# A change to a kernel

A Trainium2 kernel in raw Bass for eight cores. Each change is traced through the code before it is run; then its result is given, and at the end why.

## The inputs

From the reference program:

~~~python
kernel_name = 'mk_seq_postln_d1_jaxref_4096_555321'
def setup_inputs(seed: int = 0):
    np.random.seed(seed)
    _w = jnp.asarray
    def _L0_attn_setup():
        import jax, jax.numpy as jnp
        import numpy as np
        BLOCK_H = 32
        BLOCK_W = 32
        N_FEAT = 4096
        K_FEAT = 4096
        key = jax.random.key(seed)
        k1, k2, k3 = jax.random.split(key, 3)
        data = jax.random.normal(k1, (4, 1024, K_FEAT), dtype=jnp.float32)
        weight = jax.random.normal(k2, (N_FEAT, K_FEAT), dtype=jnp.float32) * 0.02
        nb, kb = (N_FEAT // BLOCK_H, K_FEAT // BLOCK_W)
        block_pattern = jax.random.randint(k3, (nb, kb), 0, 2, dtype=jnp.int32)
        mask = jnp.repeat(jnp.repeat(block_pattern, BLOCK_H, axis=0), BLOCK_W, axis=1)
        return {'data': data, 'weight': weight, 'mask': mask}
    _L0_attn_in = _L0_attn_setup()
    def _L0_ffn_setup():
        import jax, jax.numpy as jnp
        import numpy as np
        OUT, IN = (4096, 4096)
        PACKED = (OUT * IN + 1) // 2
        def _dequant_weight(weight_packed, scale, zero_point):
            low = (weight_packed & 15).astype(jnp.float32)
            high = (weight_packed >> 4 & 15).astype(jnp.float32)
            unpacked = jnp.stack([low, high], axis=1).reshape(-1)
            w = unpacked[:OUT * IN].reshape(OUT, IN)
            return (w - zero_point) * scale
        key = jax.random.key(seed)
        k1, k2, k3, k4, k5 = jax.random.split(key, 5)
        x = jax.random.normal(k1, (4, 2048, IN), dtype=jnp.float32)
        weight_packed = jax.random.randint(k2, (PACKED,), 0, 256, dtype=jnp.int32)
        scale = jax.random.uniform(k3, (OUT, 1), dtype=jnp.float32) * 0.01 + 0.0001
        zero_point = jax.random.uniform(k4, (OUT, 1), dtype=jnp.float32) * 8.0
        bias = jax.random.normal(k5, (OUT,), dtype=jnp.float32) * 0.02
        return {'x': x, 'weight_packed': weight_packed, 'scale': scale, 'zero_point': zero_point, 'bias': bias}
    _L0_ffn_in = _L0_ffn_setup()
    _d = {
        "L0_attn_data": _L0_attn_in["data"],
        "L0_attn_weight": _L0_attn_in["weight"],
        "L0_attn_mask": _L0_attn_in["mask"],
        "L0_ffn_weight_packed": _L0_ffn_in["weight_packed"],
        "L0_ffn_scale": _L0_ffn_in["scale"],
        "L0_ffn_zero_point": _L0_ffn_in["zero_point"],
        "L0_ffn_bias": _L0_ffn_in["bias"],
    }
    _x0 = _d["L0_attn_data"]
    _d["L0_attn_data"] = jax.random.normal(jax.random.fold_in(jax.random.key(seed), 1), (2, 4096, 4096), dtype=_x0.dtype)
    del _x0
    return _d
~~~

## The kernel

This version passes the check below.

~~~python
import numpy as np
from contextlib import ExitStack
import concourse.bass as bass
import concourse.mybir as mybir
from concourse.bass_utils import run_bass_kernel_spmd
F32 = mybir.dt.float32
BF16 = mybir.dt.bfloat16
I32 = mybir.dt.int32
AF = mybir.ActivationFunctionType
ALU = mybir.AluOpType
AX = mybir.AxisListType
N_CORES = 8
KAPPA = 0.5 ** 0.5
def build_program(D, SC):
    assert D == 4096 and SC == 1024
    C = 32
    HW = 512
    NV0 = 1
    NCG = 8
    NCH = 8
    nc = bass.Bass("TRN2", target_bir_lowering=False,
                   dynamic_dma_scratch_size=1024)
    t_xk = nc.dram_tensor("xk", [NCG, 128, 4 * SC], F32, kind="ExternalInput")
    t_w0 = nc.dram_tensor("w0", [NCG, 128, 512 * NV0], F32, kind="ExternalInput")
    t_w2 = nc.dram_tensor("w2", [4, 128, 1024], F32, kind="ExternalInput")
    t_w1 = nc.dram_tensor("w1", [C - NV0 - 1, 2, 128, 2048], F32, kind="ExternalInput")
    t_mk = nc.dram_tensor("mk", [C, 2, 128, 2048], I32, kind="ExternalInput")
    t_pk = nc.dram_tensor("pk", [NCH, 8, 64, 2048], I32, kind="ExternalInput")
    t_szb = nc.dram_tensor("szb", [NCH, 3 * HW], F32, kind="ExternalInput")
    t_sh = nc.dram_tensor("sh", [128, 1], I32, kind="ExternalInput")
    t_out = nc.dram_tensor("out", [SC, D], F32, kind="ExternalOutput")
    with ExitStack() as st_:
        E = st_.enter_context
        xbuf = E(nc.sbuf_tensor("xbuf", [128, 2 * C * HW], BF16))
        hbuf = E(nc.sbuf_tensor("hbuf", [128, 2 * C * HW], BF16))
        ring = E(nc.sbuf_tensor("ring", [128, 20480], F32))
        acc = E(nc.sbuf_tensor("acc", [128, 3072], F32))
        ones = E(nc.sbuf_tensor("ones", [128, 128], F32))
        invd = E(nc.sbuf_tensor("invd", [128, 1], F32))
        one1 = E(nc.sbuf_tensor("one1", [128, 1], F32))
        epsk = E(nc.sbuf_tensor("epsk", [128, 1], F32))
        bmr = E(nc.sbuf_tensor("bmr", [128, 2 * 2 * C], F32))
        bm = E(nc.sbuf_tensor("bm", [128, 4 * C], F32))
        shs = E(nc.sbuf_tensor("shs", [128, 1], I32))
        epsc = E(nc.sbuf_tensor("epsc", [128, 1], F32))
        mv1 = E(nc.sbuf_tensor("mv1", [128, 16], F32))
        nv1 = E(nc.sbuf_tensor("nv1", [128, 8], F32))
        rr1 = E(nc.sbuf_tensor("rr1", [128, 8], F32))
        esum = E(nc.sbuf_tensor("esum", [128, 8], F32))
        st2 = E(nc.sbuf_tensor("st2", [128, 128], F32))
        red2 = E(nc.sbuf_tensor("red2", [128, 16], F32))
        mv2 = E(nc.sbuf_tensor("mv2", [128, 16], F32))
        nv2 = E(nc.sbuf_tensor("nv2", [128, 8], F32))
        rr2 = E(nc.sbuf_tensor("rr2", [128, 8], F32))
        nm2 = E(nc.sbuf_tensor("nm2", [128, 8], F32))
        ring_bf = ring.bitcast(BF16)
        ring_i = ring.bitcast(I32)
        hst = hbuf.bitcast(F32)
        x_i = xbuf.bitcast(I32)
        x_f = xbuf.bitcast(F32)
        h_i = hbuf.bitcast(I32)
        ps = [E(nc.psum_tensor("ps%d" % i, [128, HW], F32)) for i in range(8)]
        RB_WM, RB_WR, RB_MR = 0, 32768, 57344
        def f32_at(byte, n):
            return ring[:, byte // 4: byte // 4 + n]
        def i32_at(byte, n):
            return ring_i[:, byte // 4: byte // 4 + n]
        def bf_at(byte, n):
            return ring_bf[:, byte // 2: byte // 2 + n]
        def wm_w(v, c):
            o = 4096 * (v % 4) + 128 * c
            return ring_bf[:, o: o + 128]
        def xt(h, c):
            o = C * HW * h + HW * c
            return xbuf[:, o: o + HW]
        def ht(h, v):
            o = C * HW * h + HW * v
            return hbuf[:, o: o + HW]
        def slab(v):
            return bf_at(RB_WR + 1024 * v, HW) if v < 24 else bf_at(1024 * (v - 24), HW)
        def slab4(k):
            return bf_at(RB_WR + 4096 * k, 4 * HW) if k < 6 else bf_at(4096 * (k - 6), 4 * HW)
        def hct(j, n):
            o = 2 * D * (j // 2) + 2 * HW * n + j % 2
            return bass.AP(xbuf, o, [[2 * C * HW, 128], [2, HW]])
        def x2_cols(j, c0, cn):
            o = 2 * D * (j // 2) + 2 * c0 + j % 2
            return bass.AP(xbuf, o, [[2 * C * HW, 128], [2, cn]])
        def h_tok(h, v, j):
            o = C * HW * h + HW * v + 256 * (j // 2) + j % 2
            return bass.AP(hbuf, o, [[2 * C * HW, 128], [2, 128]])
        def acc_tok(o, j):
            return bass.AP(acc, o + 256 * (j // 2) + j % 2, [[3072, 128], [2, 128]])
        def stg_at(k):
            return 24576 // 4 + 1024 * (k % 2)
        def tmp(t):
            return f32_at(8192 + 2048 * t, HW)
        def fout(j, half):
            b = RB_MR if j % 2 == 0 else 16384
            return f32_at(b + 8192 * half, 2048)
        def out_cols(j, c0, cn):
            return bass.AP(t_out, D * (256 * (j // 2) + j % 2) + c0, [[2 * D, 128], [1, cn]])
        def bcrow(n, r):
            o = 1536 * (n % 2) + HW * r
            return acc[:, o: o + HW]
        def acc_s(h):
            return acc[:, HW * h: HW * (h + 1)]
        def acc_q(h):
            return acc[:, SC + HW * h: SC + HW * (h + 1)]
        def acc_e(h):
            o = 2 * D * h + 3584
            return x_f[:, o: o + HW]
        def acc_e_tok(h, j):
            o = 2 * D * h + 3584 + 256 * (j // 2) + j % 2
            return bass.AP(x_f, o, [[C * HW, 128], [2, 128]])
        def sqb(i):
            return acc[:, 2 * SC + HW * (i % 2): 2 * SC + HW * (i % 2 + 1)]
        def ures(n, j):
            return f32_at(16384 + 2048 * (j % 4), HW) if n < NCH - 1 else tmp(2 + j % 2)
        def tslot(n, j):
            return j % 4 if n < NCH - 1 else j % 2
        def junk(t):
            return bf_at(8192 + 2048 * t, HW)
        def idx(v, h):
            if v < C - 4:
                return 2 * v + h
            return 2 * (C - 4) + 4 * h + (v - (C - 4))
        vh = sorted(((v, h) for v in range(C) for h in range(2)), key=lambda a: idx(*a))
        NWC = NCG + 4 + 2 * (C - NV0 - 1)
        def wchunk(v, j):
            return NCG + j if v == NV0 else NCG + 4 + 2 * (v - NV0 - 1) + j
        def w0_at(g):
            return RB_WR + 2048 * (g % 4)
        def w2_at(j):
            return RB_WR + 8192 + 4096 * j
        def wslot(v, j):
            return (2 * (v - NV0 - 1) + j) % 3
        def wturn(v, j):
            return (2 * (v - NV0 - 1) + j) // 3
        def bank1(v, h):
            return (2 * v + h) % 8
        BANK2 = (2, 4, 6, 1, 5, 7, 0, 3)
        def sem(name):
            return E(nc.semaphore(name))
        q_sh = sem("q_shift")
        q_x = [sem("q_x%d" % i) for i in range(4)]
        q_xl = [sem("q_x_last%d" % i) for i in range(2)]
        q_m = [sem("q_mask%d" % i) for i in range(3)]
        q_w0 = [sem("q_w_beside_x%d" % i) for i in range(4)]
        q_w2 = [sem("q_w_quarter%d" % i) for i in range(4)]
        q_w = [sem("q_w%d" % i) for i in range(3)]
        q_pk = [sem("q_packed%d" % i) for i in range(3)]
        q_bc = [sem("q_rows%d" % i) for i in range(2)]
        q_tr = [sem("q_token_order%d" % i) for i in range(2 * NCH)]
        q_out = [sem("q_out%d" % i) for i in range(4)]
        s_cst = sem("s_constants")
        s_az = sem("s_acc_zeroed")
        s_red = sem("s_mask_reduced")
        s_bm = sem("s_block_mask")
        s_xc = sem("s_x_cast")
        s_rt = sem("s_x_regrouped")
        s_wf = sem("s_w_masked")
        s_g1 = sem("s_gemm1")
        s_ev = sem("s_h_evicted")
        s_sq = sem("s_h_squared")
        s_as = sem("s_acc_sum")
        s_aq = sem("s_acc_squares")
        s_mb = sem("s_mean_bcast")
        s_st = sem("s_stats_columns")
        s_sc = sem("s_stats_scaled")
        s_nv = sem("s_negvar1")
        s_ln = sem("s_logvar1")
        s_r = sem("s_rstd1")
        s_cen = sem("s_h_centered")
        s_ea = sem("s_acc_centered")
        s_em = sem("s_centered_cols")
        s_es = sem("s_centered_sum")
        s_zs = sem("s_zero_scaled")
        s_tp = sem("s_h_blocks_turned")
        s_un = sem("s_unpacked")
        s_cast = sem("s_slab_cast")
        s_slab = sem("s_slab_free")
        s_g2 = sem("s_gemm2")
        s_a, s_b, s_c, s_x2 = sem("s_epi_scaled"), sem("s_epi_zero"), sem("s_epi_res"), sem("s_epi_x2")
        s_q2 = sem("s_squares2")
        s_red2, s_mv2, s_nv2 = sem("s_sums2"), sem("s_means2"), sem("s_negvar2")
        s_ln2, s_r2, s_nm2 = sem("s_logvar2"), sem("s_rstd2"), sem("s_shift2")
        s_fa, s_fv = sem("s_final_scalar"), sem("s_final_vector")
        blk = E(nc.Block())
        @blk.sync
        def _(e):
            def load_mask(i):
                if i >= 3:
                    e.wait_ge(s_red, i - 2)
                e.dma_start(out=i32_at(RB_MR + 8192 * (i % 3), 2048),
                            in_=t_mk.ap()[i // 2, i % 2]).then_inc(q_m[i % 3], 16)
            def load_x(g):
                if g >= 4:
                    e.wait_ge(s_xc, g - 3)
                if g < NCG - 1:
                    e.dma_start(out=hst[:, 4096 * (g % 4): 4096 * (g % 4 + 1)],
                                in_=t_xk.ap()[g]).then_inc(q_x[g % 4], 16)
                else:
                    for k in range(2):
                        o = 4096 * (g % 4) + 2048 * k
                        e.dma_start(out=hst[:, o: o + 2048],
                                    in_=t_xk.ap()[g][:, 2048 * k: 2048 * (k + 1)]
                                    ).then_inc(q_xl[k], 16)
            def load_w0(g):
                if g >= 4:
                    e.wait_ge(s_wf, g - 3)
                e.dma_start(out=f32_at(w0_at(g), 512), in_=t_w0.ap()[g]).then_inc(q_w0[g % 4], 16)
            def load_w_quarter(j):
                e.dma_start(out=f32_at(w2_at(j), 1024), in_=t_w2.ap()[j]).then_inc(q_w2[j], 16)
            def load_w(v, j):
                i = 2 * (v - NV0 - 1) + j
                e.wait_ge(s_wf, (NCG, NCG + 2, NCG + 4)[i] if i < 3 else NCG + 4 + i - 2)
                e.dma_start(out=f32_at(RB_WR + 8192 * (i % 3), 2048),
                            in_=t_w1.ap()[v - NV0 - 1, j]).then_inc(q_w[i % 3], 16)
            def load_rows(n):
                if n < 2:
                    e.wait_ge(s_st, 2)
                    e.wait_ge(s_mb, 2)
                    e.wait_ge(s_aq, 2 * C)
                else:
                    e.wait_ge(s_x2, 8 * (n - 1))
                e.dma_start(out=acc[:, 1536 * (n % 2): 1536 * (n % 2 + 1)],
                            in_=bass.AP(t_szb, 1536 * n, [[0, 128], [1, 1536]])
                            ).then_inc(q_bc[n % 2], 16)
            def move_h(n, h):
                k = 2 * n + h
                e.wait_ge(s_tp, k + 1)
                if n >= 7:
                    e.wait_ge(s_em, h + 1)
                o = stg_at(k)
                for a in range(4):
                    for b in range(4):
                        e.dma_start(
                            out=x_i[32 * b: 32 * b + 32, 2 * D * h: 2 * D * (h + 1)].rearrange(
                                "p (u n a w) -> p u n a w", u=2, n=NCH, a=4)[:, :, n, a, :],
                            in_=ring_i[32 * a: 32 * a + 32, o: o + 1024].rearrange(
                                "p (u b w) -> p u b w", u=2, b=4)[:, :, b, :]
                            ).then_inc(q_tr[k], 16)
            e.dma_start(out=shs[:], in_=t_sh.ap()).then_inc(q_sh, 16)
            for i in range(2 * NV0):
                load_mask(i)
            for g in range(NCG):
                if g == NCG - 1:
                    load_mask(2 * NV0)
                    load_mask(2 * NV0 + 1)
                load_x(g)
                load_w0(g)
            for j in range(4):
                load_w_quarter(j)
            for v in range(NV0 + 1, C):
                load_mask(2 * v)
                load_mask(2 * v + 1)
                load_w(v, 0)
                load_w(v, 1)
            load_rows(0)
            load_rows(1)
            move_h(0, 0)
            move_h(0, 1)
            for n in range(1, NCH):
                if n >= 2:
                    load_rows(n)
                move_h(n, 0)
                move_h(n, 1)
            for j in range(7):
                for half in range(2):
                    e.wait_ge(s_fv if half == 0 else s_fa, j + 1)
                    e.dma_start(out=out_cols(j, 2048 * half, 2048),
                                in_=fout(j, half)).then_inc(q_out[2 * (j % 2) + half], 16)
            for q in range(2):
                e.wait_ge(s_fv, 8 + q)
                e.dma_start(out=out_cols(7, 1024 * q, 1024),
                            in_=fout(7, 0)[:, 1024 * q: 1024 * (q + 1)]).then_inc(q_out[2], 16)
            for i in range(4):
                e.wait_ge(q_out[i], 64 if i < 2 else 80)
        @blk.gpsimd
        def _(e):
            e.memset(acc[:, 0: 2 * SC], 0.0).then_inc(s_az, 1)
            e.wait_ge(s_az, 1)
            def add_stats(i):
                v, h = vh[i]
                e.wait_ge(s_ev, i + 1)
                if v > 0:
                    e.wait_ge(s_as, idx(v - 1, h) + 1)
                e.tensor_tensor(acc_s(h), acc_s(h), ht(h, v), ALU.add).then_inc(s_as, 1)
                e.wait_ge(s_sq, i + 1)
                if v > 0:
                    e.wait_ge(s_aq, idx(v - 1, h) + 1)
                e.tensor_tensor(acc_q(h), acc_q(h), sqb(i), ALU.add).then_inc(s_aq, 1)
            def add_centered(h, v):
                e.wait_ge(s_cen, C * h + v + 1)
                if v == 1:
                    e.wait_ge(s_g1, 60 + 4 * h)
                    e.tensor_tensor(acc_e(h), ht(h, 0), ht(h, 1), ALU.add).then_inc(s_ea, 1)
                else:
                    e.wait_ge(s_ea, (C - 1) * h + v - 1)
                    e.tensor_tensor(acc_e(h), acc_e(h), ht(h, v), ALU.add).then_inc(s_ea, 1)
            def scale_zero(n):
                e.wait_ge(q_bc[n % 2], 16 * (n // 2 + 1))
                e.tensor_tensor(bcrow(n, 1), bcrow(n, 1), bcrow(n, 0), ALU.mult).then_inc(s_zs, 1)
            for i in range(2 * C - 4):
                add_stats(i)
            cuts = (1, 6, 11, 12, C)
            for t in range(4):
                add_stats(2 * C - 4 + t)
                for v in range(cuts[t], cuts[t + 1]):
                    add_centered(0, v)
            scale_zero(0)
            for v in range(1, C):
                add_centered(1, v)
            for n in range(1, NCH):
                scale_zero(n)
        @blk.vector
        def _(e):
            def reduce_mask(i):
                e.wait_ge(q_m[i % 3], 16 * (i // 3 + 1))
                src = i32_at(RB_MR + 8192 * (i % 3), 2048).rearrange("p (b n) -> p b n", b=2)
                e.tensor_reduce(bmr[:, 2 * i: 2 * i + 2], src, AX.X, ALU.add).then_inc(s_red, 1)
                e.wait_ge(s_red, i + 1)
                e.tensor_scalar(bm[:, 2 * i: 2 * i + 2], bmr[:, 2 * i: 2 * i + 2],
                                0.0, None, ALU.is_gt).then_inc(s_bm, 1)
            def cast_x(g):
                e.wait_ge(q_x[g % 4], 16 * (g // 4 + 1))
                dst = bass.AP(xbuf, 4 * g * HW,
                              [[2 * C * HW, 128], [HW, 4], [C * HW, 2], [1, HW]])
                src = hst[:, 4096 * (g % 4): 4096 * (g % 4 + 1)].rearrange(
                    "p (c h s) -> p c h s", h=2, s=HW)
                e.tensor_copy(dst, src).then_inc(s_xc, 1)
            def cast_x_last(k):
                e.wait_ge(q_xl[k], 16)
                dst = bass.AP(xbuf, (4 * (NCG - 1) + 2 * k) * HW,
                              [[2 * C * HW, 128], [HW, 2], [C * HW, 2], [1, HW]])
                o = 4096 * ((NCG - 1) % 4) + 2048 * k
                src = hst[:, o: o + 2048].rearrange("p (c h s) -> p c h s", h=2, s=HW)
                e.tensor_copy(dst, src).then_inc(s_xc, 1)
            def regroup_x(h, q):
                e.wait_ge(s_xc, NCG + 1)
                o = C * HW // 2 * h + 64 * q
                pat = [[C * HW, 128], [1, 64], [HW // 2, C]]
                e.transpose(bass.AP(h_i, o, pat), bass.AP(x_i, o, pat)).then_inc(s_rt, 1)
            def evict(i):
                v, h = vh[i]
                e.wait_ge(s_g1, i + 1)
                e.wait_ge(s_rt, 4 * h + 4)
                e.tensor_tensor(ht(h, v), ps[bank1(v, h)][:, 0:HW], ht(h, v),
                                ALU.add).then_inc(s_ev, 1)
            def unpack(n, k):
                i = 8 * n + k
                e.wait_ge(q_pk[i % 3], 16 * (i // 3 + 1))
                t = i32_at(RB_MR + 8192 * (i % 3), 2048)
                e.tensor_scalar(t, t, shs[:, 0:1], 15, ALU.logical_shift_right,
                                ALU.bitwise_and).then_inc(s_un, 1)
            def center(h, v):
                e.wait_ge(s_mb, h + 1)
                m = ps[3 * h][:, 0:HW]
                if v == 0:
                    e.wait_ge(s_as, 60 + 4 * h)
                    e.wait_ge(s_sq, 60 + 4 * h)
                e.scalar_tensor_tensor(ht(h, v), ht(h, v), KAPPA, m, ALU.mult,
                                       ALU.subtract).then_inc(s_cen, 1)
            def turn_h(n, h):
                k = 2 * n + h
                e.wait_ge(s_cen, C * h + 4 * n + 4)
                if k < 2:
                    e.wait_ge(s_g1, 2 * C)
                else:
                    e.wait_ge(q_tr[k - 2], 256)
                e.transpose(bass.AP(ring_i, stg_at(k), [[20480, 128], [32, 4], [128, 8], [1, 32]]),
                            bass.AP(h_i, C * HW // 2 * h + HW // 2 * 4 * n,
                                    [[C * HW, 128], [256, 4], [32, 8], [1, 32]])
                            ).then_inc(s_tp, 1)
            def stats1(h):
                b = ps[2] if h == 0 else ps[5]
                e.wait_ge(s_st, h + 1)
                e.tensor_copy(mv1[:, 8 * h: 8 * h + 8], b[:, 0:8]).then_inc(s_sc, 1)
                e.wait_ge(s_sc, 3 * h + 1)
                e.tensor_tensor(nv1[:, 4 * h: 4 * h + 4], mv1[:, 8 * h: 8 * h + 4],
                                mv1[:, 8 * h: 8 * h + 4], ALU.mult).then_inc(s_sc, 1)
                e.wait_ge(s_sc, 3 * h + 2)
                e.tensor_tensor(nv1[:, 4 * h: 4 * h + 4], nv1[:, 4 * h: 4 * h + 4],
                                mv1[:, 8 * h + 4: 8 * h + 8], ALU.subtract).then_inc(s_sc, 1)
            def centered_sum(h):
                e.wait_ge(s_em, h + 1)
                b = ps[BANK2[4 * h]]
                e.tensor_copy(esum[:, 4 * h: 4 * h + 4], b[:, 0:4]).then_inc(s_es, 1)
            def epi_scale(n, j):
                i = 8 * n + j
                e.wait_ge(s_g2, i + 1)
                e.wait_ge(q_bc[n % 2], 16 * (n // 2 + 1))
                e.wait_ge(s_r, j // 4 + 1)
                if n == NCH - 1:
                    e.wait_ge(s_q2, 8 * n if j < 2 else i - 1)
                elif i >= 4:
                    e.wait_ge(s_q2, i - 3)
                e.scalar_tensor_tensor(tmp(tslot(n, j)), ps[BANK2[j]][:, 0:HW], rr1[:, j: j + 1],
                                       bcrow(n, 0), ALU.mult, ALU.mult).then_inc(s_a, 1)
            def epi_zero(n, j):
                i = 8 * n + j
                if n == NCH - 1 and j < 2:
                    e.wait_ge(s_q2, 8 * n)
                elif n == NCH - 1:
                    e.wait_ge(s_x2, i - 1)
                elif i >= 4:
                    e.wait_ge(s_x2, i - 3)
                e.wait_ge(s_es, j // 4 + 1)
                e.wait_ge(s_zs, n + 1)
                e.wait_ge(q_tr[2 * n + j // 4], 256)
                e.scalar_tensor_tensor(ures(n, j), bcrow(n, 1), esum[:, j: j + 1], hct(j, n),
                                       ALU.mult, ALU.subtract, reverse1=True).then_inc(s_b, 1)
            def epi_res(n, j):
                e.wait_ge(s_b, 8 * n + j + 1)
                e.wait_ge(s_r, j // 4 + 1)
                e.scalar_tensor_tensor(ures(n, j), ures(n, j), rr1[:, j: j + 1], bcrow(n, 2),
                                       ALU.mult, ALU.add).then_inc(s_c, 1)
            def epi_x2(n, j):
                e.wait_ge(s_a, 8 * n + j + 1)
                e.wait_ge(s_c, 8 * n + j + 1)
                e.scalar_tensor_tensor(hct(j, n), tmp(tslot(n, j)), 1.0, ures(n, j),
                                       ALU.mult, ALU.add,
                                       accum_out=st2[:, 16 * j + n: 16 * j + n + 1]
                                       ).then_inc(s_x2, 1)
            def scale_group(n, g):
                for j in range(4 * g, 4 * g + 4):
                    epi_scale(n, j)
            def residual_group(n, g):
                for j in range(4 * g, 4 * g + 4):
                    epi_zero(n, j)
                for j in range(4 * g, 4 * g + 4):
                    epi_res(n, j)
            def x2_group(n, g):
                for j in range(4 * g, 4 * g + 4):
                    epi_x2(n, j)
            def stats2(j):
                e.wait_ge(s_q2, 8 * 7 + j + 1)
                e.wait_ge(s_x2, 8 * 7 + j + 1)
                e.tensor_reduce(red2[:, 2 * j: 2 * j + 2],
                                st2[:, 16 * j: 16 * j + 16].rearrange("p (k n) -> p k n", k=2),
                                AX.X, ALU.add).then_inc(s_red2, 1)
                e.wait_ge(s_red2, j + 1)
                e.tensor_scalar(mv2[:, 2 * j: 2 * j + 2], red2[:, 2 * j: 2 * j + 2],
                                -1.0 / D, None, ALU.mult).then_inc(s_mv2, 1)
                e.wait_ge(s_mv2, j + 1)
                e.scalar_tensor_tensor(nv2[:, j: j + 1], mv2[:, 2 * j: 2 * j + 1],
                                       mv2[:, 2 * j: 2 * j + 1], mv2[:, 2 * j + 1: 2 * j + 2],
                                       ALU.mult, ALU.add).then_inc(s_nv2, 1)
            def finish_cols(j, c0, cn):
                e.wait_ge(s_r2, j + 1)
                if j == 0:
                    e.wait_ge(s_cast, 64)
                if j >= 2:
                    e.wait_ge(q_out[2 * (j % 2)], 16 * (j // 2))
                e.tensor_scalar(fout(j, 0)[:, c0: c0 + cn], x2_cols(j, c0, cn),
                                mv2[:, 2 * j: 2 * j + 1], rr2[:, j: j + 1],
                                ALU.add, ALU.mult).then_inc(s_fv, 1)
            e.memset(ones[:], KAPPA / D).then_inc(s_cst, 1)
            e.memset(invd[:], 1.0 / D).then_inc(s_cst, 1)
            e.memset(one1[:], 1.0).then_inc(s_cst, 1)
            e.memset(epsk[:], 1e-5 * KAPPA * KAPPA).then_inc(s_cst, 1)
            e.memset(epsc[:], 1e-5).then_inc(s_cst, 1)
            for i in range(2 * NV0):
                reduce_mask(i)
            for g in range(NCG):
                if g == NCG - 1:
                    reduce_mask(2)
                    reduce_mask(3)
                    cast_x_last(0)
                    cast_x_last(1)
                else:
                    cast_x(g)
            regroup_x(0, 0)
            regroup_x(0, 1)
            reduce_mask(4)
            reduce_mask(5)
            regroup_x(0, 2)
            regroup_x(0, 3)
            reduce_mask(6)
            reduce_mask(7)
            evict(0)
            regroup_x(1, 0)
            regroup_x(1, 1)
            reduce_mask(8)
            reduce_mask(9)
            regroup_x(1, 2)
            regroup_x(1, 3)
            evict(1)
            reduce_mask(10)
            reduce_mask(11)
            evict(2)
            evict(3)
            evict(4)
            evict(5)
            for u in range(1, C - 4):
                if u > 2:
                    evict(2 * u)
                if u + 5 < C:
                    reduce_mask(2 * (u + 5))
                if u > 2:
                    evict(2 * u + 1)
                if u + 5 < C:
                    reduce_mask(2 * (u + 5) + 1)
            e.wait_ge(q_sh, 16)
            evict(56)
            evict(57)
            unpack(0, 0)
            evict(58)
            unpack(0, 1)
            unpack(0, 2)
            evict(59)
            unpack(0, 3)
            unpack(0, 4)
            unpack(0, 5)
            evict(60)
            for v in range(9):
                center(0, v)
            evict(61)
            unpack(0, 6)
            unpack(0, 7)
            for v in range(9, 18):
                center(0, v)
            evict(62)
            stats1(0)
            for v in range(18, 27):
                center(0, v)
            evict(63)
            for v in range(27, C):
                center(0, v)
            for v in range(C):
                if v == 16:
                    stats1(1)
                center(1, v)
            turn_h(0, 0)
            turn_h(0, 1)
            for n in range(NCH - 1):
                if n > 0:
                    scale_group(n - 1, 1)
                if n == 1:
                    centered_sum(1)
                    residual_group(0, 1)
                    x2_group(0, 1)
                unpack(n + 1, 0)
                unpack(n + 1, 1)
                unpack(n + 1, 2)
                if n > 1:
                    x2_group(n - 1, 1)
                if n > 0:
                    residual_group(n, 0)
                scale_group(n, 0)
                unpack(n + 1, 3)
                if n == 0:
                    centered_sum(0)
                    residual_group(0, 0)
                unpack(n + 1, 4)
                x2_group(n, 0)
                turn_h(n + 1, 0)
                turn_h(n + 1, 1)
                if n > 0:
                    residual_group(n, 1)
                unpack(n + 1, 5)
                unpack(n + 1, 6)
                unpack(n + 1, 7)
            n = NCH - 1
            scale_group(n - 1, 1)
            x2_group(n - 1, 1)
            epi_zero(n, 0)
            epi_res(n, 0)
            for j in range(8):
                epi_scale(n, j)
                epi_x2(n, j)
                if j < 7:
                    epi_zero(n, j + 1)
                stats2(j)
                if j < 7:
                    epi_res(n, j + 1)
                    finish_cols(j, 0, 2048)
            finish_cols(7, 0, 1024)
            finish_cols(7, 1024, 1024)
        @blk.scalar
        def _(e):
            def mask_w0(cg):
                e.wait_ge(q_w0[cg % 4], 16 * (cg // 4 + 1))
                e.wait_ge(s_bm, 2)
                for b in range(4):
                    src = f32_at(w0_at(cg) + 512 * b, 128).rearrange("p (c n) -> p c n", n=32)
                    dst = bass.AP(ring_bf, 512 * cg + 32 * b, [[40960, 128], [128, 4], [1, 32]])
                    i = e.mul(dst, src, bm[:, b: b + 1])
                i.then_inc(s_wf, 1)
            def mask_quarter(j):
                e.wait_ge(s_bm, 4)
                e.wait_ge(q_w2[j], 16)
                for b in range(4):
                    src = f32_at(w2_at(j) + 1024 * b, 256).rearrange("p (c n) -> p c n", n=32)
                    dst = bass.AP(ring_bf, 4096 + 1024 * j + 32 * b, [[40960, 128], [128, 8], [1, 32]])
                    i = e.mul(dst, src, bm[:, 4 + b: 5 + b])
                i.then_inc(s_wf, 1)
            def mask_w(v):
                if v >= 4:
                    e.wait_ge(s_g1, 2 * (v - 4) + 2)
                e.wait_ge(s_bm, 2 * v + 2)
                for j in range(2):
                    s = wslot(v, j)
                    e.wait_ge(q_w[s], 16 * (wturn(v, j) + 1))
                    for b in range(4):
                        src = f32_at(RB_WR + 8192 * s + 2048 * b, 512
                                     ).rearrange("p (c n) -> p c n", n=32)
                        dst = bass.AP(ring_bf, 4096 * (v % 4) + 2048 * j + 32 * b,
                                      [[40960, 128], [128, 16], [1, 32]])
                        i = e.mul(dst, src, bm[:, 4 * v + b: 4 * v + b + 1])
                    i.then_inc(s_wf, 1)
            def square(i):
                v, h = vh[i]
                e.wait_ge(s_ev, i + 1)
                if i >= 2:
                    e.wait_ge(s_aq, i - 1)
                e.activation(sqb(i), ht(h, v), AF.Square).then_inc(s_sq, 1)
            def load_packed(i):
                if i < 3:
                    e.wait_ge(s_red, 2 * C)
                else:
                    e.wait_ge(s_cast, i - 2)
                e.dma_start(out=i32_at(RB_MR + 8192 * (i % 3), 2048),
                            in_=bass.AP(t_pk, i * 64 * 2048,
                                        [[2048, 64], [0, 2], [1, 2048]])
                            ).then_inc(q_pk[i % 3], 16)
            def cast(n, k):
                i = 8 * n + k
                e.wait_ge(s_un, i + 1)
                if n == 0:
                    e.wait_ge(s_wf, NWC)
                    if k >= 6:
                        e.wait_ge(s_g1, 61)
                elif k < 7:
                    e.wait_ge(s_slab, 7 * (n - 1) + k + 1)
                else:
                    e.wait_ge(s_g2, 8 * n)
                e.copy(slab4(k), i32_at(RB_MR + 8192 * (i % 3), 2048)).then_inc(s_cast, 1)
                if i + 3 < 8 * NCH:
                    load_packed(i + 3)
            def rstd1(h):
                e.wait_ge(s_sc, 3 * h + 3)
                e.activation(nv1[:, 4 * h: 4 * h + 4], nv1[:, 4 * h: 4 * h + 4], AF.Ln,
                             bias=epsk[:], scale=-KAPPA * KAPPA).then_inc(s_ln, 1)
                e.wait_ge(s_ln, h + 1)
                e.activation(rr1[:, 4 * h: 4 * h + 4], nv1[:, 4 * h: 4 * h + 4], AF.Exp,
                             scale=-0.5).then_inc(s_r, 1)
            def square2(n, j):
                e.wait_ge(s_x2, 8 * n + j + 1)
                e.activation(junk(tslot(n, j)), hct(j, n), AF.Square,
                             accum_out=st2[:, 16 * j + 8 + n: 16 * j + 9 + n]).then_inc(s_q2, 1)
            e.wait_ge(s_cst, 5)
            for cg in range(NCG):
                mask_w0(cg)
            for j in range(4):
                mask_quarter(j)
            for v in range(NV0 + 1, 5):
                mask_w(v)
            for u in range(C - 5):
                square(2 * u)
                square(2 * u + 1)
                if u + 5 < C:
                    mask_w(u + 5)
            for i in range(3):
                load_packed(i)
            square(54)
            square(55)
            square(56)
            square(57)
            cast(0, 0)
            square(58)
            cast(0, 1)
            cast(0, 2)
            square(59)
            for k in range(3, 6):
                cast(0, k)
            square(60)
            square(61)
            cast(0, 6)
            cast(0, 7)
            square(62)
            rstd1(0)
            square(63)
            rstd1(1)
            for n in range(NCH - 1):
                if n > 0:
                    for t in range(4):
                        square2(n - 1, 4 + t)
                for k in range(5):
                    cast(n + 1, k)
                for t in range(4):
                    square2(n, t)
                for k in range(5, 8):
                    cast(n + 1, k)
            for t in range(4):
                square2(NCH - 2, 4 + t)
            def rstd2(j):
                e.wait_ge(s_nv2, j + 1)
                e.activation(nv2[:, j: j + 1], nv2[:, j: j + 1], AF.Ln,
                             bias=epsc[:], scale=-1.0).then_inc(s_ln2, 1)
                e.wait_ge(s_ln2, j + 1)
                e.activation(rr2[:, j: j + 1], nv2[:, j: j + 1], AF.Exp,
                             scale=-0.5).then_inc(s_r2, 1)
                e.wait_ge(s_r2, j + 1)
                e.mul(nm2[:, j: j + 1], rr2[:, j: j + 1],
                      mv2[:, 2 * j: 2 * j + 1]).then_inc(s_nm2, 1)
            def finish_half(j, c0, cn):
                e.wait_ge(s_nm2, j + 1)
                if j == 1:
                    e.wait_ge(q_tr[14], 256)
                    e.wait_ge(q_tr[15], 256)
                if j >= 2:
                    e.wait_ge(q_out[2 * (j % 2) + 1], 16 * (j // 2))
                e.activation(fout(j, 1)[:, c0: c0 + cn], x2_cols(j, 2048 + c0, cn), AF.Identity,
                             bias=nm2[:, j: j + 1], scale=rr2[:, j: j + 1]).then_inc(s_fa, 1)
            for j in range(8):
                square2(NCH - 1, j)
                rstd2(j)
                if j < 7:
                    finish_half(j, 0, 2048)
            finish_half(7, 0, 1024)
            finish_half(7, 1024, 1024)
            for q in range(2):
                e.wait_ge(s_fa, 8 + q)
                e.dma_start(out=out_cols(7, 2048 + 1024 * q, 1024),
                            in_=fout(7, 1)[:, 1024 * q: 1024 * (q + 1)]).then_inc(q_out[3], 16)
        @blk.tensor
        def _(e):
            def g1(v, c, h):
                i = e.matmul(ps[bank1(v, h)][:, 0:HW], wm_w(v, c), xt(h, c),
                             start=(c == 0), stop=(c == C - 1), skip_group_check=True)
                if c == C - 1:
                    i.then_inc(s_g1, 1)
            def run1(v, h):
                if v >= 4:
                    e.wait_ge(s_ev, idx(v - 4, h) + 1)
                for c in range(C):
                    if h == 0:
                        nc_ = 8 if v == NV0 else 16
                        if c % nc_ == 0:
                            e.wait_ge(s_wf, wchunk(v, c // nc_) + 1)
                    g1(v, c, h)
            def mean_bcast(h):
                e.wait_ge(s_as, 60 + 4 * h)
                e.matmul(ps[3 * h][:, 0:HW], ones[:], acc_s(h), start=True, stop=True,
                         skip_group_check=True).then_inc(s_mb, 1)
            def stat_cols(h):
                b = ps[2] if h == 0 else ps[5]
                e.wait_ge(s_aq, 60 + 4 * h)
                for k in range(2):
                    for j in range(4):
                        i = e.matmul(b[:, 4 * k + j: 4 * k + j + 1],
                                     acc_tok(SC * k + HW * h, j),
                                     invd[:, 0:1], start=True, stop=True,
                                     skip_group_check=True)
                i.then_inc(s_st, 1)
            def sum_cols(h):
                b = ps[BANK2[4 * h]]
                e.wait_ge(s_ea, (C - 1) * (h + 1))
                e.wait_ge(s_a, 4 * h + 1)
                for j in range(4):
                    i = e.matmul(b[:, j: j + 1], acc_e_tok(h, j),
                                 one1[:], start=True, stop=True, skip_group_check=True)
                i.then_inc(s_em, 1)
            def g2(n, j, v):
                h = j // 4
                i = e.matmul(ps[BANK2[j]][:, 0:HW], h_tok(h, v, j % 4), slab(v),
                             start=(v == 0), stop=(v == C - 1), skip_group_check=True)
                if v == C - 1:
                    i.then_inc(s_g2, 1)
                return i
            e.wait_ge(s_cst, 5)
            for cg in range(NCG):
                e.wait_ge(s_xc, cg + 1)
                e.wait_ge(s_wf, cg + 1)
                if cg < NCG - 1:
                    for c in range(4 * cg, 4 * cg + 4):
                        for v in range(NV0):
                            for h in range(2):
                                g1(v, c, h)
                else:
                    for c in range(4 * cg, 4 * cg + 2):
                        for h in range(2):
                            g1(0, c, h)
                    e.wait_ge(s_xc, NCG + 1)
                    for h in range(2):
                        for c in range(4 * cg + 2, 4 * cg + 4):
                            g1(0, c, h)
            for i in range(2 * NV0, 61):
                run1(*vh[i])
            mean_bcast(0)
            run1(*vh[61])
            stat_cols(0)
            run1(*vh[62])
            run1(*vh[63])
            for n in range(NCH - 1):
                for g in range(2):
                    for v in range(C):
                        if g == 0 and v % 4 == 0:
                            e.wait_ge(s_cast, 8 * n + v // 4 + 1)
                        if n == 0:
                            e.wait_ge(s_cen, C * g + v + 1)
                        for t in range(4):
                            j = 4 * g + t
                            if v == 0:
                                if n > 0:
                                    e.wait_ge(s_a, 8 * (n - 1) + j + 1)
                                    if n == 1 and t == 0:
                                        e.wait_ge(s_es, g + 1)
                                elif g == 0:
                                    e.wait_ge(s_sc, 1)
                                    e.wait_ge(s_ev, 61)
                                else:
                                    e.wait_ge(s_sc, 4)
                                    e.wait_ge(s_ev, 64)
                                    if t == 3:
                                        e.wait_ge(s_cen, 2 * C)
                            i = g2(n, j, v)
                        if g == 1 and v % 4 == 3 and v < C - 1:
                            i.then_inc(s_slab, 1)
                        if n == 0 and g == 0 and v == 5:
                            mean_bcast(1)
                        if n == 0 and g == 0 and v == 9:
                            stat_cols(1)
                        if n == 0 and g == 1 and v == 8:
                            sum_cols(0)
                        if n == 1 and g == 0 and v == 30:
                            sum_cols(1)
            n = NCH - 1
            for j in range(8):
                e.wait_ge(s_a, 8 * (n - 1) + j + 1)
                for v in range(C):
                    if j == 0 and v % 4 == 0:
                        e.wait_ge(s_cast, 8 * n + v // 4 + 1)
                    g2(n, j, v)
    return nc
def host_prepare(D, SC, x, W, mask, packed, scale, zp, bias, n_cores):
    C = 32
    p = np.arange(128)
    kbp = 4 * (p % 32) + p // 32
    w5 = W.reshape(32, 4, 32, 128, 32)[:, :, :, kbp, :]
    w0 = np.ascontiguousarray(
        w5[0:1].reshape(1, 4, 32, 128, 8, 4).transpose(4, 3, 0, 1, 5, 2)).reshape(8, 128, 512)
    w1 = np.ascontiguousarray(
        w5[2:].reshape(30, 4, 32, 128, 2, 16).transpose(0, 4, 3, 1, 5, 2)).reshape(30, 2, 128, 2048)
    w2 = np.ascontiguousarray(
        w5[1].reshape(4, 32, 128, 4, 8).transpose(3, 2, 0, 4, 1)).reshape(4, 128, 1024)
    m5 = mask.astype(np.int32, copy=False).reshape(32, 2, 2, 32, 128, 32)[:, :, :, :, kbp, :]
    mk = np.ascontiguousarray(m5.transpose(0, 1, 4, 2, 5, 3)).reshape(32, 2, 128, 2048)
    pk = np.ascontiguousarray(
        packed.reshape(8, 4, 4, 32, 8, 4, 64).transpose(0, 4, 6, 5, 2, 1, 3)
    ).reshape(8, 8, 64, 2048)
    szb = np.ascontiguousarray(
        np.stack([scale.reshape(-1), zp.reshape(-1), bias.reshape(-1)]).reshape(3, 8, 4, 4, 32).transpose(1, 0, 3, 2, 4)
    ).reshape(8, 1536).astype(np.float32, copy=False)
    sh = np.ascontiguousarray(((np.arange(128) % 2) * 4).astype(np.int32).reshape(128, 1))
    shared = dict(w0=w0, w2=w2, w1=w1, mk=mk, pk=pk, szb=szb, sh=sh)
    in_maps = []
    for cix in range(n_cores):
        xT = x[SC * cix: SC * (cix + 1)].T
        m = dict(shared)
        m["xk"] = np.ascontiguousarray(
            xT.reshape(128, 8, 4, SC)[kbp].transpose(1, 0, 2, 3)).reshape(8, 128, 4 * SC)
        in_maps.append(m)
    return in_maps
def kernel(L0_attn_data, L0_attn_weight, L0_attn_mask, L0_ffn_weight_packed,
           L0_ffn_scale, L0_ffn_zero_point, L0_ffn_bias):
    D = L0_attn_weight.shape[0]
    B, S, _ = L0_attn_data.shape
    SC = B * S // N_CORES
    x = np.ascontiguousarray(np.asarray(L0_attn_data, dtype=np.float32).reshape(B * S, D))
    in_maps = host_prepare(
        D, SC, x, np.asarray(L0_attn_weight, np.float32),
        np.asarray(L0_attn_mask), np.asarray(L0_ffn_weight_packed, np.int32),
        np.asarray(L0_ffn_scale, np.float32), np.asarray(L0_ffn_zero_point, np.float32),
        np.asarray(L0_ffn_bias, np.float32), N_CORES)
    nc = build_program(D, SC)
    res = run_bass_kernel_spmd(nc, in_maps, core_ids=list(range(N_CORES)))
    out = np.concatenate([np.asarray(res.results[c]["out"]) for c in range(N_CORES)], axis=0)
    out = out.reshape(B * S, 8, 4, 4, 32).transpose(0, 1, 3, 2, 4)
    return np.ascontiguousarray(out).reshape(B, S, D)
~~~

## The check

Each version is built for the chip and then run in the instruction-level simulator with its race detector on. The run must end, and the outputs must be finite and agree with the reference within bounds. A version can fail by a data race, a semaphore race, a deadlock, NaN or inf, wrong values, a read of memory that it has not written, or a refusal by the build. The simulator fills memory that was never written with NaN and refuses most reads of bytes that still belong to an earlier tile. The race detector takes semaphore waits and drains, with what follows from them, as order. Queue order serves between TensorE's matmuls and transposes, except in the row-tile case below; on another engine it does not order a compute instruction's write after an earlier compute instruction's read, whatever the distance. It also counts as data races, when nothing orders them, two engines on one PSUM bank and 32-partition quadrant, reads included; two matmuls from different row tiles of one tiling mode into one bank and quadrant; and two Pool instructions in which different Q7 cores both read or both write the same 16 partitions, the cores being counted from each operand's start partition. A wait on an engine's compute instruction covers its earlier compute instructions. Most reads of SBUF or PSUM bytes last written under another tensor's name are refused, padding included.

## Change 1, to the kernel above

~~~diff
--- before.py
+++ after.py
@@ -43,7 +43,6 @@
         bm = E(nc.sbuf_tensor("bm", [128, 4 * C], F32))
         shs = E(nc.sbuf_tensor("shs", [128, 1], I32))
         epsc = E(nc.sbuf_tensor("epsc", [128, 1], F32))
-        mv1 = E(nc.sbuf_tensor("mv1", [128, 16], F32))
         nv1 = E(nc.sbuf_tensor("nv1", [128, 8], F32))
         rr1 = E(nc.sbuf_tensor("rr1", [128, 8], F32))
         esum = E(nc.sbuf_tensor("esum", [128, 8], F32))
@@ -167,8 +166,9 @@
         s_aq = sem("s_acc_squares")
         s_mb = sem("s_mean_bcast")
         s_st = sem("s_stats_columns")
-        s_sc = sem("s_stats_scaled")
-        s_nv = sem("s_negvar1")
+        s_mc = sem("s_mean_copied")
+        s_ms = sem("s_mean_squared")
+        s_va = sem("s_acc_variance")
         s_ln = sem("s_logvar1")
         s_r = sem("s_rstd1")
         s_cen = sem("s_h_centered")
@@ -291,6 +291,10 @@
                 if v > 0:
                     e.wait_ge(s_aq, idx(v - 1, h) + 1)
                 e.tensor_tensor(acc_q(h), acc_q(h), sqb(i), ALU.add).then_inc(s_aq, 1)
+            def take_mean_square(h):
+                e.wait_ge(s_ms, h + 1)
+                e.wait_ge(s_aq, 60 + 4 * h)
+                e.tensor_tensor(acc_q(h), acc_q(h), acc_s(h), ALU.subtract).then_inc(s_va, 1)
             def add_centered(h, v):
                 e.wait_ge(s_cen, C * h + v + 1)
                 if v == 1:
@@ -309,6 +313,10 @@
                 add_stats(2 * C - 4 + t)
                 for v in range(cuts[t], cuts[t + 1]):
                     add_centered(0, v)
+                    if v == 13:
+                        take_mean_square(0)
+                    if v == 18:
+                        take_mean_square(1)
             scale_zero(0)
             for v in range(1, C):
                 add_centered(1, v)
@@ -373,16 +381,10 @@
                             bass.AP(h_i, C * HW // 2 * h + HW // 2 * 4 * n,
                                     [[C * HW, 128], [256, 4], [32, 8], [1, 32]])
                             ).then_inc(s_tp, 1)
-            def stats1(h):
-                b = ps[2] if h == 0 else ps[5]
-                e.wait_ge(s_st, h + 1)
-                e.tensor_copy(mv1[:, 8 * h: 8 * h + 8], b[:, 0:8]).then_inc(s_sc, 1)
-                e.wait_ge(s_sc, 3 * h + 1)
-                e.tensor_tensor(nv1[:, 4 * h: 4 * h + 4], mv1[:, 8 * h: 8 * h + 4],
-                                mv1[:, 8 * h: 8 * h + 4], ALU.mult).then_inc(s_sc, 1)
-                e.wait_ge(s_sc, 3 * h + 2)
-                e.tensor_tensor(nv1[:, 4 * h: 4 * h + 4], nv1[:, 4 * h: 4 * h + 4],
-                                mv1[:, 8 * h + 4: 8 * h + 8], ALU.subtract).then_inc(s_sc, 1)
+            def copy_mean(h):
+                e.wait_ge(s_mb, h + 1)
+                e.tensor_scalar(acc_s(h), ps[3 * h][:, 0:HW], 1.0 / KAPPA, None,
+                                ALU.mult).then_inc(s_mc, 1)
             def centered_sum(h):
                 e.wait_ge(s_em, h + 1)
                 b = ps[BANK2[4 * h]]
@@ -522,15 +524,15 @@
             for v in range(9, 18):
                 center(0, v)
             evict(62)
-            stats1(0)
+            copy_mean(0)
             for v in range(18, 27):
                 center(0, v)
             evict(63)
             for v in range(27, C):
                 center(0, v)
             for v in range(C):
-                if v == 16:
-                    stats1(1)
+                if v == 2:
+                    copy_mean(1)
                 center(1, v)
             turn_h(0, 0)
             turn_h(0, 1)
@@ -640,12 +642,16 @@
                 if i + 3 < 8 * NCH:
                     load_packed(i + 3)
             def rstd1(h):
-                e.wait_ge(s_sc, 3 * h + 3)
-                e.activation(nv1[:, 4 * h: 4 * h + 4], nv1[:, 4 * h: 4 * h + 4], AF.Ln,
-                             bias=epsk[:], scale=-KAPPA * KAPPA).then_inc(s_ln, 1)
+                e.wait_ge(s_st, 2)
+                e.activation(nv1[:, 4 * h: 4 * h + 4], ps[5][:, 4 * h: 4 * h + 4], AF.Ln,
+                             bias=epsk[:], scale=KAPPA * KAPPA).then_inc(s_ln, 1)
                 e.wait_ge(s_ln, h + 1)
                 e.activation(rr1[:, 4 * h: 4 * h + 4], nv1[:, 4 * h: 4 * h + 4], AF.Exp,
                              scale=-0.5).then_inc(s_r, 1)
+            def square_mean(h):
+                e.wait_ge(s_mc, h + 1)
+                e.activation(acc_s(h), acc_s(h), AF.Square,
+                             scale=(D / 128.0) ** 0.5).then_inc(s_ms, 1)
             def square2(n, j):
                 e.wait_ge(s_x2, 8 * n + j + 1)
                 e.activation(junk(tslot(n, j)), hct(j, n), AF.Square,
@@ -680,8 +686,10 @@
             cast(0, 6)
             cast(0, 7)
             square(62)
+            square(63)
+            square_mean(0)
+            square_mean(1)
             rstd1(0)
-            square(63)
             rstd1(1)
             for n in range(NCH - 1):
                 if n > 0:
@@ -746,14 +754,13 @@
                 e.matmul(ps[3 * h][:, 0:HW], ones[:], acc_s(h), start=True, stop=True,
                          skip_group_check=True).then_inc(s_mb, 1)
             def stat_cols(h):
-                b = ps[2] if h == 0 else ps[5]
-                e.wait_ge(s_aq, 60 + 4 * h)
-                for k in range(2):
-                    for j in range(4):
-                        i = e.matmul(b[:, 4 * k + j: 4 * k + j + 1],
-                                     acc_tok(SC * k + HW * h, j),
-                                     invd[:, 0:1], start=True, stop=True,
-                                     skip_group_check=True)
+                e.wait_ge(s_va, h + 1)
+                e.wait_ge(s_ev, 63)
+                for j in range(4):
+                    i = e.matmul(ps[5][:, 4 * h + j: 4 * h + j + 1],
+                                 acc_tok(SC + HW * h, j),
+                                 invd[:, 0:1], start=True, stop=True,
+                                 skip_group_check=True)
                 i.then_inc(s_st, 1)
             def sum_cols(h):
                 b = ps[BANK2[4 * h]]
@@ -791,7 +798,6 @@
                 run1(*vh[i])
             mean_bcast(0)
             run1(*vh[61])
-            stat_cols(0)
             run1(*vh[62])
             run1(*vh[63])
             for n in range(NCH - 1):
@@ -809,10 +815,9 @@
                                     if n == 1 and t == 0:
                                         e.wait_ge(s_es, g + 1)
                                 elif g == 0:
-                                    e.wait_ge(s_sc, 1)
                                     e.wait_ge(s_ev, 61)
                                 else:
-                                    e.wait_ge(s_sc, 4)
+                                    e.wait_ge(s_ln, 2)
                                     e.wait_ge(s_ev, 64)
                                     if t == 3:
                                         e.wait_ge(s_cen, 2 * C)
@@ -821,7 +826,9 @@
                             i.then_inc(s_slab, 1)
                         if n == 0 and g == 0 and v == 5:
                             mean_bcast(1)
-                        if n == 0 and g == 0 and v == 9:
+                        if n == 0 and g == 0 and v == 18:
+                            stat_cols(0)
+                        if n == 0 and g == 0 and v == 26:
                             stat_cols(1)
                         if n == 0 and g == 1 and v == 8:
                             sum_cols(0)
~~~

### Trace

1. The hunks in order.
- `mv1` removed: 64 bytes per partition freed.
- `s_sc`, `s_nv` removed; `s_mc`, `s_ms`, `s_va` added.
- Pool: `take_mean_square(h)` subtracts `acc_s(h)` from `acc_q(h)` in place, after v==13 and v==18 of the h=0 centered sums.
- Vector: `stats1` removed; `copy_mean(h)` writes `acc_s(h)` from `ps[3*h]`; placed after evict(62), and at v==2 of the second center loop.
- Scalar: `rstd1` reads `ps[5]` directly after `s_st>=2`; `square_mean(h)` squares `acc_s(h)` in place; order is now square(63), square_mean 0, 1, rstd1 0, 1.
- Tensor: `stat_cols(h)` writes `ps[5]` columns 4h..4h+3 from `acc_q`; both moved into n=0, g=0 at v==18 and v==26.
- Tensor: g=0 start loses `s_sc>=1`; g=1 waits `s_ln>=2` in place of `s_sc>=4`.

2. Algebra. `mean_bcast` gives KAPPA*mean in every partition, since ones holds KAPPA/D. `copy_mean` divides by KAPPA, so acc_s = mean. Square with scale sqrt(32) gives 32*mean². acc_q holds, per partition, the sum of 32 squares; minus 32*mean². Summed over 128 partitions times 1/D: E[h²] - 4096*mean²/4096 = variance. `rstd1` then takes Ln(KAPPA²*var + 1e-5*KAPPA²), positive now as the sign moved from -KAPPA² to +KAPPA². The old nv1 was mean²-E. Values agree. Columns: h=0 tokens in 0..3, h=1 in 4..7, matching nv1 slices.

3. Does `copy_mean(0)` overwrite acc_s(0) before its readers finish? Readers: Pool sums (waited by `mean_bcast` through `s_as>=60`) and the matmul itself (`s_mb>=1`). idx: v=28..31, h=0 occupy 56..59; h=1 60..63. So `s_as>=60` covers all h=0, and 64 all h=1. Old `stat_cols(0)` also read acc_s; it is gone. For h=1, `s_mb>=2` follows `s_as>=64`. Closed.

4. The bank of `mean_bcast`: ps[0] and ps[3]. ps[0] last held v=28,h=0 (bank 56%8=0), evicted at 57; `s_as>=60` implies `s_ev>=60`. ps[3] held bank (2*29+1)%8=3, index 61. `s_as>=64` covers. BANK2 = 2,4,6,1 for g=0; ps[0] and ps[3] are used by j=6 and 7. j=7 (t==3) waits `s_cen>=64`. j=6 on ps[0]: waits `s_ln>=2` and `s_ev>=64`. Readers of ps[0] are center(0,·) and now copy_mean(0). `s_ln>=2` follows `s_st>=2`, `s_va>=2`, and Pool's v up to 18 which needs `s_cen>=19`. g=1, v=0 also waits `s_cen>=C*g+v+1 = 33` before its t loop, covering all center(0,·) and copy_mean(0). Good. ps[3] readers copy_mean(1) and center(1) are covered by 64.

5. ps[5] as stat_cols target. Its last user: banks 2v+h ≡ 5: v=30,h=1, index 62. `s_ev>=63` covers that eviction. During g=0 ps[5] is otherwise idle: g=0 uses 2,4,6,1. First users of these: ps[2] held v=29,h=0 (57), ps[4] v=30,h=0 (58), ps[6] v=31,h=0 (59), ps[1] v=28,h=1 (60). `s_ev>=61` covers all. The removed `s_sc>=1` guarded ps[2] against the old stats copy, which no longer exists.
stat_cols(0) and (1) each use start=True on the same bank; the second clears written-bits but not data, and each is a one-matmul group. The Trainium skill (PSUM page) says only bits are cleared. ScalarE reads data only after `s_st>=2`, hence after all eight.

6. g=1 first matmul on ps[5] is j=4 (BANK2[4]=5). It waits `s_ln>=2`, after both Ln reads of ps[5]. Ln(1) comes after Exp(0) on the ScalarE queue and increments on completion; a wait covers earlier. Closed.

7. Deadlock by program order. Tensor at n=0,g=0: v=5 mean_bcast(1) needs `s_as>=64`. At v=18 the matmul loop has waited `s_cen>=19`, `s_cast>=5`; stat_cols(0) needs `s_va>=1`.
Pool: cuts (1,6,11,12,32): t=3 does add_stats(63), then v=12..31; so take_mean_square(0) comes after v=13, needing `s_cen>=14`, `s_ms>=1`. `s_ms` 1 needs ScalarE to reach square_mean(0), after square(63), which needs `s_ev>=64` and `s_aq>=62`. evict(63) follows center(0,26), copy_mean(0). Vector evict(63) needs `s_g1>=64`; the tensor issues run1(63) before g2. Pool's add_stats(63) needs `s_sq>=64`: square(63) precedes square_mean. `s_aq>=62` is add_stats(61), before. Closed for 0.

8. Index 1: take_mean_square(1) needs `s_ms>=2`, from square_mean(1), `s_mc>=2`, from copy_mean(1) on Vector, `s_mb>=2`. Tensor mean_bcast(1) at v=5 of g=0 needs `s_as>=64`, given by add_stats(63), before Pool's v=12. Vector, before copy_mean(1): center(0,·) all, center(1,0), center(1,1), together only `s_mb>=2`, `s_as>=64`, `s_sq>=64`. No dependency on Tensor beyond v=5. For the casts that v=0..18 need, cast(0,0..7) precede square_mean on ScalarE. cast k>=6 needs `s_g1>=61`, done. Later g2 v=24,28 need cast 7,8, also before. Closed.

9. Pool v==18 needs `s_cen>=19`, v up to 31: `s_cen>=32`; Vector center(0) has no wait on Pool past `s_as>=60`. add_centered at v==1 waits `s_g1>=60`. Nothing changed.

10. Reader-writer races on acc_s and acc_q. square_mean(0) writes acc_s(0) in place after `s_mc>=1`. Does Pool's add_stats read acc_s(0) later? No; idx<60 done. Pool reads it after `s_ms`. acc_q(h) subtract: earlier Pool writes waited by `s_aq>=60/64`. `acc_s(1)` occupies columns 512..1023; square_mean(1) waits `s_mc>=2`. Same-column-only, [128] on own partitions: Q7 cores keep their 16.

11. Is `load_rows` ordered after these? It writes acc columns 0..1535 (n=0) and 1536..3071 (n=1) after `s_st>=2`, `s_mb>=2`, `s_aq>=64`. acc_q(1) spans 1536..2047, sqb 2048..3071. `s_st>=2` follows `s_va>=2` and both stat_cols; `s_va>=2` follows `s_ms>=2`, `s_aq>=64`; the sqb reads by Pool precede. The ScalarE write of sqb precedes too. Is Pool's last access to acc_s the subtract? Yes. Closed.

12. nv1: Ln writes columns first; Exp waits `s_ln>=h+1`. rr1 read by epi_scale after `s_r`; unaffected. `epsk` set before `s_cst>=5`. Does anyone else use `s_sc`, `mv1`? epi_scale uses `s_r`; none printed remain. Activation scale is a plain float, bias for Square default as before. `copy_mean` is VectorE PSUM to SBUF fp32, legal; scalar2 None as in reduce_mask.

13. Does epi_scale block? Vector after centers and turn_h: `turn_h(0,0)` needs `s_g1>=64`. Then unpack, scale_group(0,0) needs `s_g2` of g=0 and `s_r>=1`; g=0 finishes after stat_cols(1), `s_va>=2`, independent of Vector beyond copy_mean. sum_cols(0) at g=1 v==8 waits `s_ea>=31` and `s_a>=1`; ScalarE after rstd1 runs casts. Tensor g=1 waits `s_ln>=2`: ScalarE rstd1 waits `s_st>=2`, already issued. turn_h staging at byte 24576 overlaps slab v 24..31? Bytes 0..8191 there; no. Closed.

14. PSUM bank clash: ScalarE reads ps[5] while Tensor uses other banks; copy_mean(0) and center(0) share VectorE on ps[0], and ps[3] matmul precedes `s_mb>=2`. No other engine touches them. Precision: fp32 subtraction, mean² small against E[h²]; accurate.

15. Nothing found open. The riskiest new access is ScalarE's direct read of `ps[5]` against g=1's j=4 matmuls, closed by `e.wait_ge(s_ln, 2)`; the next is acc_s reuse before load_rows, closed by `s_st>=2`. Forecast: it passes.

Verdict before the run: it passes the check (chance of passing: 88 in 100).

### Result

The version passed the check.

## Why change 1 passed

A near version failed with a data race:

~~~text
PsumBankConflict: PSUM bank conflict (core 0): PE WRITE(ps5) and the earlier Activation READ(ps5) both use PSUM bank 5, partitions 0-31, and nothing orders them: the earlier instruction is Activation instruction #374 and engine PE is only synchronized with Activation instructions through #373.
Prior Instruction I-3823 : ACT Activation out=[dt.float32@nv1_set:[[8, 128], [1, 4]]] in=[dt.float32@ps5_set:[[512, 128], [1, 4]], dt.float32@epsk_set:[[1, 128], [1, 1]], 0.5000000000000001, 0] func=ActivationFunctionType.Ln  update:S[s_logvar1]++1
[cut]
~~~

From that version to this one:

~~~diff
--- before.py
+++ after.py
@@ -312,9 +312,9 @@
             for t in range(4):
                 add_stats(2 * C - 4 + t)
-                if t == 1:
-                    take_mean_square(0)
                 for v in range(cuts[t], cuts[t + 1]):
                     add_centered(0, v)
-                    if v == 20:
+                    if v == 13:
+                        take_mean_square(0)
+                    if v == 18:
                         take_mean_square(1)
             scale_zero(0)
@@ -643,5 +643,5 @@
                     load_packed(i + 3)
             def rstd1(h):
-                e.wait_ge(s_st, h + 1)
+                e.wait_ge(s_st, 2)
                 e.activation(nv1[:, 4 * h: 4 * h + 4], ps[5][:, 4 * h: 4 * h + 4], AF.Ln,
                              bias=epsk[:], scale=KAPPA * KAPPA).then_inc(s_ln, 1)
@@ -827,7 +827,7 @@
                         if n == 0 and g == 0 and v == 5:
                             mean_bcast(1)
-                        if n == 0 and g == 0 and v == 12:
+                        if n == 0 and g == 0 and v == 18:
                             stat_cols(0)
-                        if n == 0 and g == 0 and v == 24:
+                        if n == 0 and g == 0 and v == 26:
                             stat_cols(1)
                         if n == 0 and g == 1 and v == 8:
~~~

Both `stat_cols` calls now write `ps[5]`: columns 0 to 3 for h=0, 4 to 7 for h=1. ScalarE then reads that bank directly in `rstd1`. Disjoint columns give no protection: the message and the Trainium skill (PSUM page) count a conflict per bank and 32-partition quadrant, and on the chip colliding reads return wrong data.

The line that keeps it right is `e.wait_ge(s_st, 2)` in `rstd1`: neither Ln starts until the second group of matmuls has completed.

The near version had `e.wait_ge(s_st, h + 1)`, so Ln for h=0 could run after the first group. The matmuls of `stat_cols(1)` wait for `s_va` to reach 2, which follows `s_ms` at 2, that is `square_mean(1)`. On the ScalarE queue that stands just before Ln for h=0. This fits "only synchronized with Activation instructions through #373", with the read as #374. The message does not print h, but the code settles the pair. Before `rstd1(0)` ScalarE issues 288 mask multiplies, 64 squares, 8 casts, 11 DMA starts and 2 `square_mean`, 373 in all, so #374 is Ln for h=0. The g=1 matmuls into `ps[5]` wait for both Ln, which leaves `stat_cols(1)` as the writer.

The later g=1 matmuls into `ps[5]` are held separately by `e.wait_ge(s_ln, 2)`. The moved `stat_cols` positions add no order between the pair.

The trace in hindsight. The forecast was right. Step 5 decided it: "ScalarE reads data only after `s_st>=2`, hence after all eight" closes exactly the pair that the near version left open. Step 6 closes the next writer of the bank through `s_ln>=2`. Step 15 ranks the j=4 matmuls as the riskiest meeting, while the near version's run points to `stat_cols(1)`. The result settles, for the simulator, the slot of Pool's two subtractions and the reuse of `acc`; the chip was not run.

To carry over. When another engine starts to read a PSUM bank that several small matmul groups fill, check that each read waits for the last group into that bank, or that the groups after the read wait for it, since disjoint columns do not separate them.
